# First attention: causal masking of the exponentiated score tiles moved from TensorE to GpSimd

A Trainium2 kernel in raw Bass, reviewed for correctness before it was run.

## The reference

~~~python
import numpy as np
import jax
import jax.numpy as jnp
def _softmax(x, axis=-1):
    return jax.nn.softmax(x, axis=axis)
def _gelu(x):
    return jax.nn.gelu(x, approximate=True)
def _silu(x):
    return jax.nn.silu(x)
def _sigmoid(x):
    return jax.nn.sigmoid(x)
def _layernorm(x, axis=-1, eps=1e-05):
    m = jnp.mean(x, axis=axis, keepdims=True)
    v = jnp.var(x, axis=axis, keepdims=True)
    return (x - m) / jnp.sqrt(v + eps)
def _scatter_add(tgt, idx, src, axis=0):
    return tgt.at[idx].add(src)
def _segment_sum(src, seg, n):
    return jax.ops.segment_sum(src, seg, n)
kernel_name = 'mk_seq_preln_d2_jaxref_r8_9b059a'
def setup_inputs(seed: int=0):
    np.random.seed(seed)
    _w = jnp.asarray
    def _L0_attn_setup():
        import jax, jax.numpy as jnp
        import numpy as np
        B, S, D = (2, 256, 256)
        H = 16
        HD = D // H
        key = jax.random.key(seed)
        k1, k2, k3, k4, k5 = jax.random.split(key, 5)
        x = jax.random.normal(k1, (B, S, D), dtype=jnp.bfloat16)
        W_qkv = (jax.random.normal(k2, (D, 3 * D), dtype=jnp.float32) * (1.0 / np.sqrt(D))).astype(jnp.bfloat16)
        b_qkv = (jax.random.normal(k3, (3 * D,), dtype=jnp.float32) * 0.02).astype(jnp.bfloat16)
        W_out = (jax.random.normal(k4, (D, D), dtype=jnp.float32) * (1.0 / np.sqrt(D))).astype(jnp.bfloat16)
        b_out = (jax.random.normal(k5, (D,), dtype=jnp.float32) * 0.02).astype(jnp.bfloat16)
        return {'x': x, 'W_qkv': W_qkv, 'b_qkv': b_qkv, 'W_out': W_out, 'b_out': b_out}
    _L0_attn_in = _L0_attn_setup()
    def _L0_ffn_setup():
        import jax, jax.numpy as jnp
        import numpy as np
        TOP_K = 2
        key = jax.random.key(seed)
        k1, k2, k3, k4, k5 = jax.random.split(key, 5)
        B, S, H, O, E = (2, 128, 256, 256, 8)
        hidden_states = jax.random.normal(k1, (B, S, H), dtype=jnp.float32)
        router_w = jax.random.normal(k2, (O * E, H), dtype=jnp.float32) * 0.02
        router_b = jnp.zeros((O * E,), dtype=jnp.float32)
        expert_w = jax.random.normal(k3, (E, O, H), dtype=jnp.float32) * 0.02
        expert_b = jnp.zeros((E, O), dtype=jnp.float32)
        return {'hidden_states': hidden_states, 'router_w': router_w, 'router_b': router_b, 'expert_w': expert_w, 'expert_b': expert_b}
    _L0_ffn_in = _L0_ffn_setup()
    def _L1_attn_setup():
        import jax, jax.numpy as jnp
        import numpy as np
        import math
        B, S, H, Dh, Dr, HID, C = (2, 256, 16, 128, 64, 256, 64)
        def _linear(x, w, b):
            return x @ w.T + b
        def _rope(x):
            d = x.shape[-1]
            s = x.shape[2]
            inv_freq = 1.0 / 10000.0 ** (jnp.arange(0, d, 2, dtype=jnp.float32) / d)
            sinusoid = jnp.arange(s, dtype=jnp.float32)[:, None] * inv_freq[None, :]
            sin, cos = (jnp.sin(sinusoid), jnp.cos(sinusoid))
            x1 = x[..., 0::2]
            x2 = x[..., 1::2]
            rot = jnp.stack([x1 * cos - x2 * sin, x1 * sin + x2 * cos], axis=-1)
            return rot.reshape(x.shape)
        key = jax.random.key(seed)
        ks = jax.random.split(key, 9)
        sc = 0.02
        return {'x': jax.random.normal(ks[0], (B, S, HID), jnp.float32), 'd_kv_w': jax.random.normal(ks[1], (C, HID), jnp.float32) * sc, 'd_kv_b': jnp.zeros((C,), jnp.float32), 'u_k_w': jax.random.normal(ks[2], (H * Dh, C), jnp.float32) * sc, 'u_k_b': jnp.zeros((H * Dh,), jnp.float32), 'u_v_w': jax.random.normal(ks[3], (H * Dh, C), jnp.float32) * sc, 'u_v_b': jnp.zeros((H * Dh,), jnp.float32), 'd_q_w': jax.random.normal(ks[4], (C, HID), jnp.float32) * sc, 'd_q_b': jnp.zeros((C,), jnp.float32), 'u_q_w': jax.random.normal(ks[5], (H * Dh, C), jnp.float32) * sc, 'u_q_b': jnp.zeros((H * Dh,), jnp.float32), 'qr_w': jax.random.normal(ks[6], (H * Dr, C), jnp.float32) * sc, 'qr_b': jnp.zeros((H * Dr,), jnp.float32), 'out_w': jax.random.normal(ks[7], (HID, H * Dh), jnp.float32) * sc, 'out_b': jnp.zeros((HID,), jnp.float32)}
    _L1_attn_in = _L1_attn_setup()
    def _L1_ffn_setup():
        import jax, jax.numpy as jnp
        import numpy as np
        HIDDEN = 256
        INTER = 1024
        SCALE = 64.0
        def fwht(x):
            orig_shape = x.shape
            n = orig_shape[-1]
            x = x.reshape(-1, n)
            h = 1
            while h < n:
                x = x.reshape(-1, n // (2 * h), 2, h)
                a, b = (x[:, :, 0, :], x[:, :, 1, :])
                x = jnp.stack([a + b, a - b], axis=2).reshape(-1, n)
                h *= 2
            return (x / jnp.sqrt(jnp.asarray(n, x.dtype))).reshape(orig_shape)
        key = jax.random.key(seed)
        ks = jax.random.split(key, 8)
        inp = jax.random.normal(ks[0], (4, 256, HIDDEN), dtype=jnp.float32)
        SU_ug = jnp.where(jax.random.bernoulli(ks[1], 0.5, (HIDDEN,)), 1.0, -1.0).astype(jnp.float32)
        SU_dp = jnp.where(jax.random.bernoulli(ks[2], 0.5, (INTER,)), 1.0, -1.0).astype(jnp.float32)
        Wscale_ug = jax.random.uniform(ks[3], (2 * INTER,), jnp.float32, 0.5, 1.5)
        Wscale_dp = jax.random.uniform(ks[4], (HIDDEN,), jnp.float32, 0.5, 1.5)
        W_up = jax.random.normal(ks[5], (INTER, HIDDEN), dtype=jnp.float32) * 0.02
        W_gate = jax.random.normal(ks[6], (INTER, HIDDEN), dtype=jnp.float32) * 0.02
        W_down = jax.random.normal(ks[7], (HIDDEN, INTER), dtype=jnp.float32) * 0.02
        return {'input': inp, 'SU_ug': SU_ug, 'SU_dp': SU_dp, 'Wscale_ug': Wscale_ug, 'Wscale_dp': Wscale_dp, 'W_up': W_up, 'W_gate': W_gate, 'W_down': W_down}
    _L1_ffn_in = _L1_ffn_setup()
    _d = {'L0_attn_x': _L0_attn_in['x'], 'L0_attn_W_qkv': _L0_attn_in['W_qkv'], 'L0_attn_b_qkv': _L0_attn_in['b_qkv'], 'L0_attn_W_out': _L0_attn_in['W_out'], 'L0_attn_b_out': _L0_attn_in['b_out'], 'L0_ffn_router_w': _L0_ffn_in['router_w'], 'L0_ffn_router_b': _L0_ffn_in['router_b'], 'L0_ffn_expert_w': _L0_ffn_in['expert_w'], 'L0_ffn_expert_b': _L0_ffn_in['expert_b'], 'L1_attn_d_kv_w': _L1_attn_in['d_kv_w'], 'L1_attn_d_kv_b': _L1_attn_in['d_kv_b'], 'L1_attn_u_k_w': _L1_attn_in['u_k_w'], 'L1_attn_u_k_b': _L1_attn_in['u_k_b'], 'L1_attn_u_v_w': _L1_attn_in['u_v_w'], 'L1_attn_u_v_b': _L1_attn_in['u_v_b'], 'L1_attn_d_q_w': _L1_attn_in['d_q_w'], 'L1_attn_d_q_b': _L1_attn_in['d_q_b'], 'L1_attn_u_q_w': _L1_attn_in['u_q_w'], 'L1_attn_u_q_b': _L1_attn_in['u_q_b'], 'L1_attn_qr_w': _L1_attn_in['qr_w'], 'L1_attn_qr_b': _L1_attn_in['qr_b'], 'L1_attn_out_w': _L1_attn_in['out_w'], 'L1_attn_out_b': _L1_attn_in['out_b'], 'L1_ffn_SU_ug': _L1_ffn_in['SU_ug'], 'L1_ffn_SU_dp': _L1_ffn_in['SU_dp'], 'L1_ffn_Wscale_ug': _L1_ffn_in['Wscale_ug'], 'L1_ffn_Wscale_dp': _L1_ffn_in['Wscale_dp'], 'L1_ffn_W_up': _L1_ffn_in['W_up'], 'L1_ffn_W_gate': _L1_ffn_in['W_gate'], 'L1_ffn_W_down': _L1_ffn_in['W_down']}
    _x0 = _d['L0_attn_x']
    _d['L0_attn_x'] = jax.random.normal(jax.random.fold_in(jax.random.key(seed), 1), (1, 2048, 256), dtype=_x0.dtype)
    del _x0
    return _d
def reference(L0_attn_x, L0_attn_W_qkv, L0_attn_b_qkv, L0_attn_W_out, L0_attn_b_out, L0_ffn_router_w, L0_ffn_router_b, L0_ffn_expert_w, L0_ffn_expert_b, L1_attn_d_kv_w, L1_attn_d_kv_b, L1_attn_u_k_w, L1_attn_u_k_b, L1_attn_u_v_w, L1_attn_u_v_b, L1_attn_d_q_w, L1_attn_d_q_b, L1_attn_u_q_w, L1_attn_u_q_b, L1_attn_qr_w, L1_attn_qr_b, L1_attn_out_w, L1_attn_out_b, L1_ffn_SU_ug, L1_ffn_SU_dp, L1_ffn_Wscale_ug, L1_ffn_Wscale_dp, L1_ffn_W_up, L1_ffn_W_gate, L1_ffn_W_down):
    def _L0_attn_ref(x, W_qkv, b_qkv, W_out, b_out):
        import jax, jax.numpy as jnp
        import numpy as np
        B, S, D = (2, 256, 256)
        H = 16
        HD = D // H
        n_batch, n_tokens, _ = x.shape
        qkv = x @ W_qkv + b_qkv
        q, k, v = jnp.split(qkv, 3, axis=-1)
        q_h = q.reshape(n_batch, n_tokens, H, HD).transpose(0, 2, 1, 3)
        k_h = k.reshape(n_batch, n_tokens, H, HD).transpose(0, 2, 1, 3)
        v_h = v.reshape(n_batch, n_tokens, H, HD).transpose(0, 2, 1, 3)
        scale = jnp.asarray(np.sqrt(HD), dtype=x.dtype)
        coef = jnp.einsum('bhqd,bhkd->bhqk', q_h, k_h) / scale
        causal = jnp.tril(jnp.ones((n_tokens, n_tokens), dtype=bool))
        coef = jnp.where(causal[None, None], coef, jnp.asarray(-jnp.inf, dtype=coef.dtype))
        attn = jax.nn.softmax(coef, axis=-1)
        att_h = jnp.einsum('bhqk,bhkd->bhqd', attn, v_h)
        att = att_h.transpose(0, 2, 1, 3).reshape(n_batch, n_tokens, D)
        return att @ W_out + b_out
    def _L0_ffn_ref(hidden_states, router_w, router_b, expert_w, expert_b):
        import jax, jax.numpy as jnp
        import numpy as np
        TOP_K = 2
        B, S, H = hidden_states.shape
        E, O, _ = expert_w.shape
        T = B * S
        h = hidden_states.reshape(T, H)
        logits = (h @ router_w.T + router_b).reshape(T, O, E)
        probs = jax.nn.softmax(logits.astype(jnp.float32), axis=-1)
        w, sel = jax.lax.top_k(probs, TOP_K)
        w = w / jnp.sum(w, axis=-1, keepdims=True)
        w = w.astype(h.dtype)
        t_idx = jnp.arange(T)[:, None, None]
        c = jnp.zeros((T, E), dtype=h.dtype).at[t_idx, sel].add(w)
        expert_out = jnp.einsum('th,eoh->teo', h, expert_w) + expert_b[None, :, :]
        final = jnp.einsum('te,teo->to', c, expert_out)
        return final.reshape(B, S, O)
    def _L1_attn_ref(x, d_kv_w, d_kv_b, u_k_w, u_k_b, u_v_w, u_v_b, d_q_w, d_q_b, u_q_w, u_q_b, qr_w, qr_b, out_w, out_b):
        import jax, jax.numpy as jnp
        import numpy as np
        import math
        B, S, H, Dh, Dr, HID, C = (2, 256, 16, 128, 64, 256, 64)
        def _linear(x, w, b):
            return x @ w.T + b
        def _rope(x):
            d = x.shape[-1]
            s = x.shape[2]
            inv_freq = 1.0 / 10000.0 ** (jnp.arange(0, d, 2, dtype=jnp.float32) / d)
            sinusoid = jnp.arange(s, dtype=jnp.float32)[:, None] * inv_freq[None, :]
            sin, cos = (jnp.sin(sinusoid), jnp.cos(sinusoid))
            x1 = x[..., 0::2]
            x2 = x[..., 1::2]
            rot = jnp.stack([x1 * cos - x2 * sin, x1 * sin + x2 * cos], axis=-1)
            return rot.reshape(x.shape)
        b, s, _ = x.shape
        kv_c = _linear(x, d_kv_w, d_kv_b)
        k_c = _linear(kv_c, u_k_w, u_k_b).reshape(b, s, H, Dh)
        k_r = _linear(kv_c, qr_w, qr_b).reshape(b, s, H, Dr)
        v = _linear(kv_c, u_v_w, u_v_b).reshape(b, s, H, Dh)
        q_c_lat = _linear(x, d_q_w, d_q_b)
        q_c = _linear(q_c_lat, u_q_w, u_q_b).reshape(b, s, H, Dh)
        q_r = _linear(q_c_lat, qr_w, qr_b).reshape(b, s, H, Dr)
        q_r = _rope(q_r.transpose(0, 2, 1, 3)).transpose(0, 2, 1, 3)
        k_r = _rope(k_r.transpose(0, 2, 1, 3)).transpose(0, 2, 1, 3)
        q = jnp.concatenate([q_c, q_r], axis=-1)
        k = jnp.concatenate([k_c, k_r], axis=-1)
        scale = 1.0 / math.sqrt(Dh + Dr)
        scores = jnp.einsum('bqhd,bkhd->bhqk', q, k) * scale
        probs = jax.nn.softmax(scores, axis=-1)
        ctx = jnp.einsum('bhqk,bkhd->bqhd', probs, v).reshape(b, s, H * Dh)
        return _linear(ctx, out_w, out_b)
    def _L1_ffn_ref(input, SU_ug, SU_dp, Wscale_ug, Wscale_dp, W_up, W_gate, W_down):
        import jax, jax.numpy as jnp
        import numpy as np
        HIDDEN = 256
        INTER = 1024
        SCALE = 64.0
        def fwht(x):
            orig_shape = x.shape
            n = orig_shape[-1]
            x = x.reshape(-1, n)
            h = 1
            while h < n:
                x = x.reshape(-1, n // (2 * h), 2, h)
                a, b = (x[:, :, 0, :], x[:, :, 1, :])
                x = jnp.stack([a + b, a - b], axis=2).reshape(-1, n)
                h *= 2
            return (x / jnp.sqrt(jnp.asarray(n, x.dtype))).reshape(orig_shape)
        n = SU_ug.shape[0]
        x = input.reshape(-1, n)
        x = fwht(x * SU_ug) / SCALE
        x_up = x @ W_up.T * (Wscale_ug[:INTER] * SCALE)
        x_gate = x @ W_gate.T * (Wscale_ug[INTER:] * SCALE)
        x = jax.nn.silu(x_gate) * x_up
        x = fwht(x * SU_dp) / SCALE
        x = x @ W_down.T * (Wscale_dp * SCALE)
        return x.reshape(input.shape)
    x = L0_attn_x
    x = x + _L0_attn_ref(_layernorm(x, axis=-1), L0_attn_W_qkv, L0_attn_b_qkv, L0_attn_W_out, L0_attn_b_out)
    x = x + _L0_ffn_ref(_layernorm(x, axis=-1), L0_ffn_router_w, L0_ffn_router_b, L0_ffn_expert_w, L0_ffn_expert_b)
    x = x + _L1_attn_ref(_layernorm(x, axis=-1), L1_attn_d_kv_w, L1_attn_d_kv_b, L1_attn_u_k_w, L1_attn_u_k_b, L1_attn_u_v_w, L1_attn_u_v_b, L1_attn_d_q_w, L1_attn_d_q_b, L1_attn_u_q_w, L1_attn_u_q_b, L1_attn_qr_w, L1_attn_qr_b, L1_attn_out_w, L1_attn_out_b)
    x = x + _L1_ffn_ref(_layernorm(x, axis=-1), L1_ffn_SU_ug, L1_ffn_SU_dp, L1_ffn_Wscale_ug, L1_ffn_Wscale_dp, L1_ffn_W_up, L1_ffn_W_gate, L1_ffn_W_down)
    return x
_drawn_inputs = setup_inputs
def setup_inputs(seed=0):
    import zlib
    import numpy as np
    out = dict(_drawn_inputs(seed))
    spreads = {'L0_ffn_router_b': (0.0, 0.1),
     'L0_ffn_expert_b': (0.0, 0.1),
     'L1_attn_d_kv_b': (0.0, 0.1),
     'L1_attn_u_k_b': (0.0, 0.1),
     'L1_attn_u_v_b': (0.0, 0.1),
     'L1_attn_d_q_b': (0.0, 0.1),
     'L1_attn_u_q_b': (0.0, 0.1),
     'L1_attn_qr_b': (0.0, 0.1),
     'L1_attn_out_b': (0.0, 0.1)}
    factors = {}
    for name, (base, spread) in spreads.items():
        noise = np.random.default_rng([zlib.crc32(name.encode()), seed]).standard_normal(out[name].shape)
        drawn = base * np.exp(spread * noise) if base else spread * noise
        out[name] = jnp.asarray(drawn.astype(out[name].dtype))
    for name, factor in factors.items():
        out[name] = (out[name] * factor).astype(out[name].dtype)
    return out
~~~

## The kernel before

This version passed the check below.

Parts that the change does not touch are left out, as marked.

~~~python
from contextlib import ExitStack
import concourse.bass as bass
import numpy as np
from concourse import mybir
F32 = mybir.dt.float32
BF16 = mybir.dt.bfloat16
F16 = mybir.dt.float16
F32R = mybir.dt.float32r
ACT = mybir.ActivationFunctionType
ALU = mybir.AluOpType
AX_X = mybir.AxisListType.X
P = 128
BANK = 512
EPS = 1e-5
MASKED = -1e30
class Chain:
    def __init__(self, sem):
        self.sem, self.n = sem, 0
    def next(self):
        self.n += 1
        return self.n
def walked(order):
# ... lines 23 to 28 left out
def decoder_two_layers(nc, x_in, wq0, bq0, wk0, bk0, wv, bv, wout, bout, rwT, ewT, eb3, c_pick,
# ... lines 30 to 32 left out
    T, D = x_in.shape[1], x_in.shape[2]
    NT, KD, NB = T // P, D // P, T // BANK
    NH, HD = 16, 16
    E, O = 8, D
    EO = E * O
    C, DH = 64, 128
    INTER = wupT.shape[1]
    NI = INTER // P
    pe, dve, act, pool, sp = nc.tensor, nc.vector, nc.scalar, nc.gpsimd, nc.sync
    top = ExitStack()
    def sb(ctx, name, shape, dt=F32, side=None):
        return ctx.enter_context(nc.sbuf_tensor(name, shape, dt, side=side))
    def sem(name):
        return top.enter_context(nc.semaphore(name))
    def eight_banks(ctx, use):
        single = [ctx.enter_context(nc.psum_tensor(f"{n}{use}", [P, w * BANK], F32))
# ... lines 49 to 55 left out
    ident = sb(top, "ident", [P, P])
    identb = sb(top, "identb", [P, P], BF16)
    x2 = sb(top, "x2", [P, NT, D])
    rden = sb(top, "rden", [P, 2])
# ... lines 60 to 123 left out
    def first_attention():
        L = ExitStack()
        sb(L, "handed_on", [P, NT * 9])
        norm = norm_tiles(L, 0)
        H = ExitStack()
# ... lines 129 to 132 left out
        maskf = sb(L, "maskf", [P, P])
        maskb = sb(L, "maskb", [P, P], BF16)
        PAIRS, W = NH // 2, HD + 1
        wq_s, wk_s = (sb(L, f"{n}_s", [P, KD, PAIRS + 1, P], BF16) for n in ("wq", "wk"))
# ... lines 137 to 139 left out
        bv_s = sb(L, "bv_s", [P, D], BF16)
        wout_s = sb(L, "wout_s", [P, KD, D], BF16)
        bout_s = sb(L, "bout_s", [P, D], BF16)
        blocks = sb(L, "blocks", [P, 4, P], BF16)
        vtok = sb(L, "vtok", [P, NT, NH, W], BF16)
        wq_p, wk_p = (sb(L, f"{n}_p", [P, KD, P], BF16) for n in ("wq", "wk"))
        b_p = sb(L, "b_p", [P, 2])
        v_p = sb(L, "v_p", [P, 2, NT, 2, W], BF16)
        qA = sb(L, "qA", [P, 2, 2, BANK], BF16)
        kT = sb(L, "kT", [P, 2, T], BF16)
        qB = sb(L, "qB", [P, 2, T], BF16)
        pm = sb(L, "pm", [P, 2, 4, NB])
        nmp = sb(L, "nmp", [P, P], BF16)
        nmT = sb(L, "nmT", [P, 2, P], BF16)
        N = ExitStack()
        rf, ef = (sb(N, n, [P, KD, EO]) for n in ("rf", "ef"))
        N.close()
        M = ExitStack()
        ctx0 = sb(M, "ctx0", [P, NT, D], BF16)
        ctx0T = sb(M, "ctx0T", [P, KD, T], BF16)
        PT = sb(M, "PT0", [P, 2, 4 * 3 * BANK + 10 * P], BF16)
        sums = sb(M, "sums", [P, 2, NT, W])
        rs = sb(M, "rs", [P, 2, NT])
        half = (slice(0, 64), slice(64, P))
        x_loaded = [sem(f"a_loaded_x{g}") for g in range(2)]
        loaded_const, loaded_qk, loaded_v, loaded_out = (sem(f"a_loaded_{n}") for n in ("c", "qk", "v", "o"))
        loaded_e, loaded_b, loaded_r, loaded_pick = (sem(f"a_loaded_{n}") for n in ("e", "b", "r", "p"))
        biased = sem("a_biased")
        var_ready, root_ready, rows_ready = sem("a_var"), sem("a_root"), sem("a_rows")
        turned, by_vector, by_scalar = sem("a_turned"), sem("a_byv"), sem("a_bys")
        v_ready, v_taken = sem("a_v_ready"), sem("a_v_taken")
        staged, valued = sem("a_staged"), sem("a_valued")
        cast_e, cast_r, cast_b = sem("a_cast_e"), sem("a_cast_r"), sem("a_cast_b")
        halved, rested_b = sem("a_halved"), sem("a_rested_b")
        qk_ready, qk_taken = sem("a_qk_ready"), sem("a_qk_taken")
        max_ready, max_taken = sem("a_max_ready"), sem("a_max_taken")
        row_max, shift_turned, shift_taken = sem("a_row_max"), sem("a_shift_turned"), sem("a_shift_taken")
        q_copied, shifted = sem("a_q_copied"), sem("a_shifted")
        score_ready, exp_done = sem("a_score_ready"), sem("a_exp_done")
        pv_done, pv_taken, normed = sem("a_pv_done"), sem("a_pv_taken"), sem("a_normed")
        ct_ready, ct_taken = sem("a_ct_ready"), sem("a_ct_taken")
        out_ready, out_taken = sem("a_out_ready"), sem("a_out_taken")
        HT = NT // 2
        LEAD = 42
        def maxima(pair, c):
            n, after = 0, (pair, c + 1) if c < 3 else (pair + 1, 0)
            pending = (pair, c - 1) if c else (pair - 1, 3)
            for r in range(4):
                for h in range(2):
                    for j in range(c + 1):
                        group = [("max", pair, c, r, h, j)]
                        n += 1
                        if n == 2 and pending[0] >= 0:
                            group.append(("shift", *pending))
                        if n == 3 and after[0] < PAIRS:
                            group.append(("keys", *after))
                        if n == (10 if c else 7) and after[0] < PAIRS:
                            group.append(("queries", *after))
                        if (n, c) == (14, 2) and pair + 1 < PAIRS:
                            group.append(("stage", pair + 1))
                        if n == 8 * (c + 1):
                            group.append(("row_max", pair, c))
                            if (pair, c) == (PAIRS - 1, 3):
                                group.append(("shift", pair, c))
                        yield group
        def weighted(pair, c, h):
            for r in range(3):
                yield [("pv", pair, c, h, r)]
            norm_tiles_of = [("norm", pair, h, 4 * c, 4)] if pair == PAIRS - 1 else [("norm", pair, h, 0, NT)] if c == 3 else []
            yield [("pv", pair, c, h, 3), ("take", pair, c, h)] + norm_tiles_of
        def steps():
            yield ("stage", 0)
            yield ("keys", 0, 0)
            yield ("queries", 0, 0)
            yield ("halve", 0)
            ahead = (group for pair in range(PAIRS) for c in range(4) for group in maxima(pair, c))
            for n in range(LEAD):
                yield from next(ahead)
                if n % 3 == 2 and n // 3 < NT // 2:
# ... lines 219 to 222 left out
            for pair in range(PAIRS):
                yield ("values", pair)
                for c in range(4):
                    for h in range(2):
                        for q in range(2 * c + 2):
                            yield ("exp", pair, c, h, q)
                            yield from next(ahead, ())
                            if q >= 1:
# ... lines 231 to 243 left out
        order = list(steps())
        done = ordinals(order)
        def qk_count(pair, c):
            return done["keys", pair, c] + 2 * done["queries", pair, c]
        def unit(pair, c, h):
            return 8 * pair + 2 * c + h
        def exp_pieces(c, q):
            at = 4 * c * BANK
            if q < 2 * c:
# ... lines 253 to 256 left out
        def exp_width(c, q):
            _, off, r = exp_pieces(c, q)[-1]
            return off + BANK - r * P - exp_pieces(c, q)[0][1]
        def tensor():
            turn_tensor(hA, identb[:, :], BF16, rows_ready, turned, by_vector, by_scalar)
            for (kind, *at), n in walked(order):
                if kind in ("keys", "queries"):
# ... lines 264 to 274 left out
                elif kind == "project":
# ... lines 276 to 279 left out
                        pe.wait_ge(loaded_v, 32)
                    for t in (2 * g, 2 * g + 1):
                        cols = slice((t % 2) * D, (t % 2 + 1) * D)
                        pe.matmul(psO[:, cols], identb[:, :], bv_s[:, :], start=True, stop=False)
                        for k in range(KD):
                            ins = pe.matmul(psO[:, cols], hAT[:, k, t * P:(t + 1) * P], wv_s[:, k, :],
                                            start=False, stop=(k == KD - 1))
                    ins.then_inc(v_ready, 1)
                elif kind == "max":
                    pair, c, r, h, j = at
                    w = BANK if j < c else (r + 1) * P
                    bank = psT[n["max"] % 2]
                    if n["max"] >= 2:
                        pe.wait_ge(max_taken, n["max"] - 1)
                    if (r, h, j) == (0, 0, 0):
                        pe.wait_ge(qk_taken, qk_count(pair, c))
                    ins = pe.matmul(bank[:, 0:w], qA[:, c % 2, h, r * P:(r + 1) * P],
                                    kT[:, pair % 2, j * BANK:j * BANK + w], start=True, stop=(j < c))
                    if j == c:
                        ins = pe.matmul(bank[:, r * P:(r + 1) * P], identb[:, :], maskb[:, :], start=False, stop=True)
                    ins.then_inc(max_ready, 1)
                elif kind == "shift":
                    pair, c = at
                    pe.wait_ge(row_max, done["row_max", pair, c])
                    pe.wait_ge(qk_taken, n["keys"] + 2 * n["queries"])
                    if n["shift"]:
                        pe.wait_ge(shift_taken, n["shift"])
                    pe.transpose(psP[:, :].bitcast(BF16)[:, 0:P], nmp[:, :], identb[:, :]).then_inc(shift_turned, 1)
                elif kind == "exp":
                    pair, c, h, q = at
                    x = 2 * (n["exp"] % 2)
                    if n["exp"] >= 2:
                        pe.wait_ge(exp_done, n["exp"] - 1)
                    pe.wait_ge(shifted, 2 * done["shift", pair, c])
                    pieces = exp_pieces(c, q)
                    first = pieces[0][1]
                    for m, off, r in pieces:
                        w = BANK - r * P
                        bank = psS[:, x * BANK + off - first:x * BANK + off - first + w]
                        diag = m >= 4 * c
                        ins = pe.matmul(bank, kT[:, pair % 2, m * P:(m + 1) * P],
                                        qB[:, h, c * BANK + r * P:(c + 1) * BANK], start=True, stop=not diag)
                        if diag:
                            ins = pe.matmul(bank[:, 0:P], maskb[:, :], identb[:, :], start=False, stop=True)
                    ins.then_inc(score_ready, 1)
                elif kind == "pv":
                    pair, c, h, r = at
                    place = {4 * c: 4 * c * BANK, 4 * c + 1: 4 * c * BANK + BANK - P,
                             4 * c + 2: 4 * c * BANK + BANK + P, 4 * c + 3: 4 * c * BANK + BANK + 2 * P}
                    if r == 0:
                        pe.wait_ge(exp_done, done["exp", pair, c, h, 2 * c + 1])
                        if n["take"]:
                            pe.wait_ge(pv_taken, n["take"])
                        else:
                            pe.wait_ge(v_taken, HT)
                        pe.wait_ge(valued, pair + 1)
                    for m in range(4 * c + r + 1):
                        off = place.get(m, m * BANK) + r * P
                        ins = pe.matmul(psO[:, r * W:(r + 1) * W], PT[:, h, off:off + P], v_p[:, pair % 2, m, h, :],
                                        start=(m == 0), stop=(m == 4 * c + r))
                    if r == 3:
                        ins.then_inc(pv_done, 1)
                elif kind == "end":
                    c, = at
                    pe.wait_ge(max_taken, n["max"])
                    pe.wait_ge(normed, n["norm"])
                    if c == 0:
                        pe.wait_ge(loaded_out, 32)
                        pe.wait_ge(shift_taken, n["shift"])
                        pe.wait_ge(qk_taken, n["keys"] + 2 * n["queries"])
                    else:
                        pe.wait_ge(ct_taken, c)
                    for k in range(KD):
                        for m in range(4):
                            ins = pe.transpose(psTb[0][:, (4 * k + m) * P:(4 * k + m + 1) * P],
                                               ctx0[:, 4 * c + m, k * P:(k + 1) * P], identb[:, :])
                    ins.then_inc(ct_ready, 1)
                    pe.wait_ge(ct_taken, c + 1)
                    for g, bank in enumerate((psP, psT[1])):
                        if c:
                            pe.wait_ge(out_taken, 2 * (c - 1) + g + 1)
                        for a in range(2):
                            t = 4 * c + 2 * g + a
                            cols = slice(a * D, (a + 1) * D)
                            pe.matmul(bank[:, cols], identb[:, :], bout_s[:, :], start=True, stop=False)
                            for k in range(KD):
                                ins = pe.matmul(bank[:, cols], ctx0T[:, k, t * P:(t + 1) * P], wout_s[:, k, :],
                                                start=False, stop=(k == KD - 1))
                        ins.then_inc(out_ready, 1)
        def vector():
# ... lines 370 to 372 left out
            dve.wait_ge(loaded_const, 32)
            dve.tensor_copy(identb[:, :], ident[:, :])
            dve.tensor_copy(maskb[:, :], maskf[:, :]).then_inc(dve_step.sem, 1)
            dve.wait_ge(dve_step.sem, dve_step.next())
            stats, mv, rstd = norm
# ... lines 378 to 401 left out
            for (kind, *at), n in walked(order):
# ... lines 403 to 409 left out
                elif kind == "row_max":
# ... lines 411 to 414 left out
                    dve.tensor_reduce(nmp[:, :].rearrange("p (h c) -> p h c", h=2)[:, :, 32:36],
                                      pm[:, :, :, 0:c + 1], AX_X, ALU.max, negate=True).then_inc(row_max, 1)
                elif kind == "shift":
                    pair, c = at
# ... lines 419 to 422 left out
                    if pair:
                        dve.wait_ge(score_ready, done["exp", pair - 1, c, 1, 2 * c + 1])
                    dve.tensor_copy(qB[:, :, c * BANK:(c + 1) * BANK], qA[:, c % 2, :, :]).then_inc(q_copied, 1)
                elif kind == "norm":
                    pair, h, first, count = at
# ... lines 428 to 450 left out
        def scalar():
# ... lines 452 to 467 left out
            for (kind, *at), n in walked(order):
# ... lines 469 to 490 left out
                elif kind == "keys":
                    pair, c = at
                    act.wait_ge(qk_ready, n["keys"] + n["queries"] + 1)
                    if pair >= 2:
                        act.wait_ge(score_ready, done["exp", pair - 2, 3, 1, 7])
                    act.activation(kT[:, pair % 2, c * BANK:(c + 1) * BANK], psP[:, :], ACT.Identity,
                                   bias=b_p[:, 1:2], scale=1.0).then_inc(qk_taken, 1)
                elif kind == "queries":
# ... lines 499 to 502 left out
                    for h, rows in enumerate(half):
                        act.activation(qA[rows, c % 2, h, :], psP[rows, :], ACT.Identity, bias=b_p[rows, 0:1],
                                       scale=HD ** -0.5).then_inc(qk_taken, 1)
                elif kind == "exp":
                    pair, c, h, q = at
                    x, u = 2 * (n["exp"] % 2), unit(pair, c, h)
                    first, width = exp_pieces(c, q)[0][1], exp_width(c, q)
                    act.wait_ge(score_ready, n["exp"] + 1)
                    if n["exp"] == 0:
                        act.wait_ge(halved, 1)
                    if u >= 2:
                        act.wait_ge(pv_done, u - 1)
                    act.activation(PT[:, h, first:first + width], psS[:, x * BANK:x * BANK + width], ACT.Exp).then_inc(exp_done, 1)
                elif kind == "take":
                    pair, c, h = at
                    act.wait_ge(pv_done, n["take"] + 1)
                    if pair:
                        act.wait_ge(normed, 2 * (pair - 1) + h + 1)
                    act.copy(sums[:, h, 4 * c:4 * c + 4, :], psO[:, 0:4 * W].rearrange("p (r w) -> p r w", w=W)).then_inc(pv_taken, 1)
        def gpsimd():
            for (kind, *at), n in walked(order):
                if kind == "stage":
                    pair, = at
                    if pair == 0:
                        pool.wait_ge(loaded_qk, 5 * 16)
                        pool.wait_ge(biased, 1)
                    if n["keys"]:
                        pool.wait_ge(qk_ready, n["keys"] + n["queries"])
                        pool.wait_ge(qk_taken, n["keys"] + 2 * n["queries"])
                    for dst, src in ((wq_p, wq_s), (wk_p, wk_s)):
                        if pool_step.n:
                            pool.wait_ge(pool_step.sem, pool_step.n)
                        pool.tensor_copy(dst[:, :, :], src[:, :, pair, :]).then_inc(staged, 1)
                        pool.wait_ge(staged, 4 * n["stage"] + (1 if dst is wq_p else 2))
                    pool.tensor_copy(b_p[:, 0:1], bq_f[:, pair:pair + 1]).then_inc(staged, 1)
                    pool.wait_ge(staged, 4 * n["stage"] + 3)
                    pool.tensor_copy(b_p[:, 1:2], bk_f[:, pair:pair + 1]).then_inc(staged, 1)
                    pool.wait_ge(staged, 4 * n["stage"] + 4)
                elif kind == "halve":
                    what, = at
                    if what == 0:
                        pool.wait_ge(cast_e, 1)
                        pool.tensor_tensor(ew2[1][:, :, :], ef[:, :, :], ew2[0][:, :, :].bitcast(F32), ALU.subtract).then_inc(halved, 1)
                    else:
                        pool.wait_ge(cast_r, 1)
                        pool.tensor_tensor(rw2[1][:, :, :], rf[:, :, :], rw2[0][:, :, :].bitcast(F32), ALU.subtract).then_inc(halved, 1)
                    pool.wait_ge(halved, what + 1)
                elif kind == "part":
                    part, = at
                    if part == 2:
                        continue
                    rows = slice(0, 96) if part == 0 else slice(64, 96)
                    pool.wait_ge(cast_b, (1, 3)[part])
                    pool.tensor_tensor(bf[rows, :], bf[rows, :], b3[rows, :], ALU.subtract).then_inc(rested_b, 1)
                    pool.wait_ge(rested_b, part + 1)
                elif kind == "values":
                    pair, = at
                    if n["take"]:
                        pool.wait_ge(pv_done, n["take"])
                    else:
                        pool.wait_ge(v_taken, HT)
                    pool.tensor_copy(v_p[:, pair % 2, :, :, :], vtok[:, :, pair * 2:pair * 2 + 2, :]).then_inc(valued, 1)
                    pool.wait_ge(valued, pair + 1)
                elif kind == "shift":
                    pair, c = at
                    pool.wait_ge(shift_taken, n["shift"] + 1)
                    pool.wait_ge(q_copied, n["shift"] + 1)
                    for h, rows in enumerate((slice(32, 64), slice(96, P))):
                        pool.tensor_tensor(qB[rows, h, c * BANK:(c + 1) * BANK].rearrange("p (r q) -> p r q", r=4),
                                           nmT[rows, c % 2:c % 2 + 1, :].broadcast_to([32, 4, P]), blocks[rows, :, :],
                                           ALU.mult).then_inc(shifted, 1)
                        pool.wait_ge(shifted, 2 * n["shift"] + h + 1)
        def sync():
            sp.dma_start(x1[:, 0:HT, :], x_in[0].rearrange("(t p) d -> p t d", p=P)[:, 0:HT, :]).then_inc(x_loaded[0], 16)
            sp.dma_start(ident[:, :], c_ident).then_inc(loaded_const, 16)
            sp.dma_start(maskf[:, :], c_mask).then_inc(loaded_const, 16)
            for g in range(2):
                sp.wait_ge(x_loaded[g], 16)
            sp.dma_start(ef[:, :, :], ewT.rearrange("(k p) n -> p k n", p=P)).then_inc(loaded_e, 16)
            sp.wait_ge(turned, 4)
            sp.dma_start(bf[:, :], eb3).then_inc(loaded_b, 16)
            sp.dma_start(rf[:, :, :], rwT.rearrange("(k p) n -> p k n", p=P)).then_inc(loaded_r, 16)
            sp.dma_start(pick[:, :, :], c_pick).then_inc(loaded_pick, 16)
            sp.wait_ge(loaded_pick, 16)
        sync()
        scalar()
        vector()
        tensor()
        gpsimd()
        nc.all_engine_barrier()
        M.close()
        L.close()
    first_attention()
    early = ExitStack()
    trig = sb(early, "trig", [P, 2, T], side="right")
# ... lines 598 to 610 left out
    SECOND_LOADS = 19 * 16
# ... lines 612 to 629 left out
    def mixture():
# ... lines 631 to 633 left out
        quad = [banks.enter_context(nc.psum_tensor(f"psE{b}", [P, 4 * BANK], F32)) for b in range(2)]
        psT = [quad[1][:, b * BANK:(b + 1) * BANK] for b in range(2)]
        psTb = [bank.bitcast(BF16) for bank in psT]
        L = ExitStack()
        sb(L, "handed_over", [P, NT * 9])
        hBT = sb(L, "hBT", [P, KD, T], F32R)
        N = ExitStack()
# ... lines 641 to 673 left out
        def tensor():
            turn_tensor(hB, identb[:, :], BF16, rows_ready, turned, by_vector, by_scalar)
            def products(to, t, parts, q, cols):
                for s in range(2):
                    for k in range(KD):
                        pe.matmul(to, hBT[:, k, t * P:(t + 1) * P], parts[s][:, k, cols],
                                  start=(s == 0 and k == 0), stop=False)
                return pe.matmul(to, pick[:, q, :], b3[:, cols], start=False, stop=True)
            def logits(t):
                for j in range(4):
# ... lines 684 to 686 left out
            def shift(t):
                for j in range(4):
                    pe.wait_ge(under_ready, 2 * t + j // 2 + 1)
                    pe.matmul(bank(t, j), out_of[:, :], under[:, 2 * j:2 * j + 2, :],
                              start=False, stop=False, skip_group_check=True)
                    pe.wait_ge(high_ready, t + 1)
                    pe.matmul(bank(t, j), minus[:, :], lse_hi[:, None, :].broadcast_to([P, 2, O]),
                              start=False, stop=False, skip_group_check=True)
                    pe.wait_ge(low_ready, t + 1)
                    pe.matmul(bank(t, j), minus[:, :], lse_lo[:, None, :].broadcast_to([P, 2, O]),
                              start=False, stop=True, skip_group_check=True).then_inc(shifted, 1)
            def experts(t):
                for j in range(4):
# ... lines 700 to 857 left out
    INTO_TAIL = 9
# ... lines 859 to 875 left out
    def second_attention():
        nonlocal psS, psT, psO, psP, psTb, eight
        L = ExitStack()
        SCALE = float(DH + C) ** -0.5
        LIFT = 14.0
        KV_TOP = 1024.0
# ... lines 882 to 891 left out
        KW, ONE, REST = 2 * C + 2, C, C + 2
        kv16 = sb(L, "kv16", [P, NT, KW], F16)
        BT_all = sb(L, "BT", [P, 3, NH // 2, D], BF16)
        BT = [BT_all[:, s, :, :] for s in range(3)]
# ... lines 896 to 901 left out
        HB = 2 * BANK
        eight.close()
        banks = ExitStack()
        psS = banks.enter_context(nc.psum_tensor("psS6", [P, 3, HB], F32))
        psO = banks.enter_context(nc.psum_tensor("psOb", [P, BANK], F32))
        psP = banks.enter_context(nc.psum_tensor("psPb", [P, BANK], F32))
        filled, weights_in = sem("b_filled"), sem("b_weights")
        beta_h = sb(L, "beta_h", [P, 1])
        def place_weights(head):
            done = 9 * head
            for r in range(2):
                for w, src in ((wr_hi[r], qr_hi[r]), (wr_lo[r], qr_lo[r])):
                    for rows in (rotary, latent):
                        pool.tensor_copy(w[rows, rows], src[rows, head, :]).then_inc(weights_in, 1)
                        done += 1
                        pool.wait_ge(weights_in, done)
        def prepare():
            N = ExitStack()
# ... lines 920 to 928 left out
            PER = NT // NB
# ... lines 930 to 937 left out
            unit_ready, kv_scaled, kv_ready, kv_high = sem("l_unit"), sem("l_kv_scaled"), sem("l_kv"), sem("l_kv_high")
            cleared, bt_high, bt_rest, bt_mid = sem("l_cleared"), sem("l_bt_high"), sem("l_bt_rest"), sem("l_bt_mid")
            qr_low, bt_low, offset = sem("l_qr_low"), sem("l_bt_low"), sem("l_offset")
            def tensor():
                pe.wait_ge(second_loaded, SECOND_LOADS)
                for g in range(8):
# ... lines 944 to 946 left out
                    for s in range(2):
                        h = 4 * m + 2 * s + odd
                        ins = pe.matmul(six[g % 4][0:C, s * D:(s + 1) * D], uv_s[:, h, :], outw_s[:, h, :], start=True, stop=True)
                    ins.then_inc(bt_ready, 1)
                for g in range(2):
                    for m in range(8):
                        ins = pe.matmul(six[4 + g][0:C, m * C:(m + 1) * C], uq_s[:, 8 * g + m, :], uk_s[:, 8 * g + m, :],
                                        start=True, stop=True)
                    ins.then_inc(fold_ready, 1)
                def turn(j):
# ... lines 957 to 987 left out
                for h in range(NH):
                    ins = pe.matmul(psP[0:C, D + h:D + h + 1], uk_s[:, h, :], bq_s[:, h:h + 1], start=True, stop=True)
                ins.then_inc(small_ready, 1)
                pe.wait_ge(cleared, 1)
                pe.wait_ge(kv_scaled, 1)
                for g in range(NB):
# ... lines 994 to 997 left out
            def vector():
# ... lines 999 to 1031 left out
                def latent_rest(j):
# ... lines 1033 to 1036 left out
                    dve.tensor_reduce(top_kv[latent, j:j + 1], lat_hi[latent, cols].bitcast(F32), AX_X, ALU.max,
                                      apply_absolute_value=True).then_inc(dve_step.sem, 1)
                    dve_step.next()
                def query_rest(r):
# ... lines 1041 to 1129 left out
            def gpsimd():
                pool.memset(kv16[:, :, ONE:ONE + 1], 1.0)
                pool.memset(kv16[:, :, ONE + 1:REST], 0.0).then_inc(pool_step.sem, 1)
                pool.wait_ge(pool_step.sem, pool_step.next())
                pool.memset(kvs[rotary, :], 0.0).then_inc(cleared, 1)
                pool.wait_ge(cleared, 1)
                for j in range(NB):
                    cols = slice(j * BANK, (j + 1) * BANK)
# ... lines 1138 to 1163 left out
        G = ExitStack()
# ... lines 1165 to 1169 left out
        QS, RING = 5, 4
        BATCH, LATER = 4, 9
# ... lines 1172 to 1188 left out
        folded, rested = sem("b_folded"), sem("b_rested")
        score_ready, half_min, shift_ready, exp_done = sem("b_score"), sem("b_half_min"), sem("b_shift"), sem("b_exp")
        high_done, low_done = sem("b_high"), sem("b_low")
        landed = [sem(f"b_landed{s}") for s in range(RING)]
# ... lines 1193 to 1203 left out
        Q = BANK // P
        TILES = NH * NT
# ... lines 1206 to 1240 left out
        def out_bank(n):
            if not in_tail(n):
                return psO[:, BANK // 2:BANK]
            q = n - (TILES - INTO_TAIL)
# ... lines 1245 to 1267 left out
        def tensor():
            def project(head, piece):
# ... lines 1270 to 1278 left out
                if kind < 2:
                    pe.matmul(bank, wr_lo[kind][:, :], lat_hi[:, cols], start=True, stop=False)
                    pe.matmul(bank, wr_hi[kind][:, :], lat_lo[:, cols], start=False, stop=False)
                    pe.matmul(bank, wr_hi[kind][:, :], lat_hi[:, cols], start=False, stop=True).then_inc(piece_ready, 1)
                else:
                    fl2, fh2 = (w[:, head:head + 2, :].rearrange("p a n -> p (a n)") for w in (fold_lo, fold_hi))
                    pe.matmul(bank, fl2, lat_hi[0:C, cols], start=True, stop=False)
                    pe.matmul(bank, fh2, lat_lo[0:C, cols], start=False, stop=False)
                    pe.matmul(bank, fh2, lat_hi[0:C, cols], start=False, stop=True).then_inc(piece_ready, 1)
            def scores(n, g):
                if n >= TILES:
# ... lines 1290 to 1293 left out
                if 2 * n + g >= 3:
                    pe.wait_ge(exp_done, 2 * n + g - 2)
                if head == 0 and i % 4 == 0 and g == 0:
                    pe.wait_ge(rests_done, i // 4 + 1)
# ... lines 1298 to 1308 left out
                for m in range(2):
                    bank = psS[:, (2 * n + g) % 3, m * BANK:(m + 1) * BANK]
                    k = slice((2 * g + m) * BANK, (2 * g + m + 1) * BANK)
                    pe.matmul(bank, q_lo[:, slot, q], k_hi[b][:, k], start=True, stop=False)
                    pe.matmul(bank, q_hi[:, slot, q], k_lo[b][:, k], start=False, stop=False)
                    ins = pe.matmul(bank, q_hi[:, slot, q], k_hi[b][:, k], start=False, stop=True)
                ins.then_inc(score_ready, 1)
            def context(n, g):
                if not 0 <= n < TILES:
                    return
                s = half_at(n, g)
# ... lines 1320 to 1325 left out
                for m in range(HB // P):
                    block = g * (HB // P) + m
                    pe.matmul(psO[:, 0:KW], partsT[:, s, 0, m, :], kv16[:, block, :], start=(block == 0), stop=False)
                    ins = pe.matmul(psO[:, 0:REST], partsT[:, s, 1, m, :], kv16[:, block, 0:REST],
                                    start=False, stop=(block == NT - 1))
                ins.then_inc(pv_done, 1)
            def spread(i):
                u, k, c = spread_out[i]
                if i == 0:
                    pe.wait_ge(up_loaded, 16 * len(spread_out))
                    pe.wait_ge(small_loaded, 5 * 16)
                if unit_places[i] is not None:
                    pe.wait_ge(exp_done, 2 * TILES - (2, 1, 0)[(unit_places[i][0] - 2) % 3])
                if i == 7:
                    pe.wait_ge(up_low, 1)
# ... lines 1341 to 1344 left out
            def output(n):
                if not has_output(n):
                    return
                b, place = batch(n), n % BATCH
# ... lines 1349 to 1369 left out
            for n in range(TILES + 2):
                scores(n + 1, 0)
                scores(n + 1, 1)
                if n < TILES and piece_at(n) is not None:
                    project(n // NT + 1, piece_at(n))
                context(n - 2, 0)
# ... lines 1376 to 1379 left out
            for kind, *at in order:
# ... lines 1381 to 1407 left out
                elif kind == "weights":
                    pe.wait_ge(butterflied, 2 * len(halvings))
                    pe.wait_ge(tail_added, INTO_TAIL)
                    for i in range(NI):
                        if i >= 2:
                            pe.wait_ge(down_taken, i - 1)
                        pe.matmul((psO, psP)[i % 2][:, 0:D], had[:, 0, :], last[:, i, :],
                                  start=True, stop=True).then_inc(down_ready, 1)
                elif kind == "down":
                    c, = at
# ... lines 1418 to 1427 left out
        def vector():
# ... lines 1429 to 1451 left out
            def whole_min(n):
# ... lines 1453 to 1455 left out
                if n >= 2:
                    dve.wait_ge(exp_done, 2 * n - 2)
                dve.tensor_scalar(shift[:, n % 2:n % 2 + 1], lows[:, n % 2, 0:1], lows[:, n % 2, 1:2],
                                  LIFT * float(np.log(2.0)), ALU.min, ALU.add).then_inc(shift_ready, 1)
# ... lines 1460 to 1465 left out
            def invert(n):
                if not 0 <= n < TILES:
                    return
                dve.wait_ge(pv_done, 2 * n + 2)
                if has_output(n + 2 - LATER) and not in_tail(n + 2 - LATER):
                    dve.wait_ge(out_ready, outputs(n + 2 - LATER) + 1)
                if n >= 2:
# ... lines 1473 to 1535 left out
            for n in range(TILES + 2):
# ... lines 1537 to 1539 left out
                whole_min(n + 1)
                if n < TILES and piece_at(n) is not None:
                    (rotate, rotate, rest)[piece_at(n) % 3](n // NT + 1, piece_at(n))
                invert(n - 2)
# ... lines 1544 to 1595 left out
        def scalar():
# ... lines 1597 to 1616 left out
            def exponential(n, g):
# ... lines 1618 to 1623 left out
                act.activation(prob[:, g, :], psS[:, (2 * n + g) % 3, :], ACT.Exp, bias=shift[:, n % 2:n % 2 + 1],
                               scale=-1.0).then_inc(exp_done, 1)
            def high(n, g):
                if n >= TILES:
                    return
                s = half_at(n, g)
                act.wait_ge(exp_done, 2 * n + g + 1)
                if turns(n, g) > 1:
                    act.wait_ge(landed[s], 16 * (turns(n, g) - 1))
                act.copy(parts[:, s, 0, :], prob[:, g, :]).then_inc(high_done, 1)
            def normalise(n):
                if not 0 <= n < TILES:
                    return
                act.wait_ge(inverted, n + 1)
# ... lines 1638 to 1647 left out
            def take_output(n):
                if not has_output(n) or in_tail(n):
                    return
                act.wait_ge(out_ready, outputs(n) + 1)
# ... lines 1652 to 1668 left out
            for n in range(TILES + 3):
# ... lines 1670 to 1677 left out
                if ahead and n % NT in (4, 7, 10, 13):
                    round_keys(n // NT + 1, n % NT // 3 - 1)
                if ahead and piece_at(n) is not None and piece_at(n) % 3 == 2:
                    fold(n // NT + 1, piece_at(n), 2 * (n + 1))
                high(n, 1)
# ... lines 1683 to 1857 left out
def kernel(**inputs):
# ... lines 1859 to 1862 left out
    T, D = a["L0_attn_x"].shape[1:]
    NH, HD, C, DH, E = 16, 16, 64, 128, 8
# ... lines 1865 to 1922 left out
    for name, v in lay.items():
        v = np.ascontiguousarray(v)
        arrays[f"in_{name}"] = v
        args.append(nc.dram_tensor(f"in_{name}", v.shape, mybir.dt.from_np(v.dtype), kind="ExternalInput").ap())
    out = nc.dram_tensor("out_x", (1, T, D), F32, kind="ExternalOutput").ap()
# ... lines 1928 to 1931 left out
~~~

## The change

The first attention stage used to mask each diagonal score block with an extra matmul that added -1e30 in PSUM before the exponential. This version drops those matmuls, lets ScalarE exponentiate the raw blocks, and has GpSimd zero the entries with key above query in place in `PT` with `affine_select`. A new semaphore `cleared` counts the four diagonal blocks of each (pair, chunk, head) unit. The weighted-sum matmuls wait on it instead of on `exp_done`, which takes work off TensorE.

~~~diff
--- before.py
+++ after.py
@@ -175,8 +175,9 @@
         max_ready, max_taken = sem("a_max_ready"), sem("a_max_taken")
         row_max, shift_turned, shift_taken = sem("a_row_max"), sem("a_shift_turned"), sem("a_shift_taken")
         q_copied, shifted = sem("a_q_copied"), sem("a_shifted")
         score_ready, exp_done = sem("a_score_ready"), sem("a_exp_done")
+        cleared = sem("a_cleared")
         pv_done, pv_taken, normed = sem("a_pv_done"), sem("a_pv_taken"), sem("a_normed")
         ct_ready, ct_taken = sem("a_ct_ready"), sem("a_ct_taken")
         out_ready, out_taken = sem("a_out_ready"), sem("a_out_taken")
         HT = NT // 2
@@ -315,20 +316,17 @@
                     first = pieces[0][1]
                     for m, off, r in pieces:
                         w = BANK - r * P
                         bank = psS[:, x * BANK + off - first:x * BANK + off - first + w]
-                        diag = m >= 4 * c
                         ins = pe.matmul(bank, kT[:, pair % 2, m * P:(m + 1) * P],
-                                        qB[:, h, c * BANK + r * P:(c + 1) * BANK], start=True, stop=not diag)
-                        if diag:
-                            ins = pe.matmul(bank[:, 0:P], maskb[:, :], identb[:, :], start=False, stop=True)
+                                        qB[:, h, c * BANK + r * P:(c + 1) * BANK], start=True, stop=True)
                     ins.then_inc(score_ready, 1)
                 elif kind == "pv":
                     pair, c, h, r = at
                     place = {4 * c: 4 * c * BANK, 4 * c + 1: 4 * c * BANK + BANK - P,
                              4 * c + 2: 4 * c * BANK + BANK + P, 4 * c + 3: 4 * c * BANK + BANK + 2 * P}
                     if r == 0:
-                        pe.wait_ge(exp_done, done["exp", pair, c, h, 2 * c + 1])
+                        pe.wait_ge(cleared, 4 * unit(pair, c, h) + 4)
                         if n["take"]:
                             pe.wait_ge(pv_taken, n["take"])
                         else:
                             pe.wait_ge(v_taken, HT)
@@ -554,8 +552,17 @@
                     rows = slice(0, 96) if part == 0 else slice(64, 96)
                     pool.wait_ge(cast_b, (1, 3)[part])
                     pool.tensor_tensor(bf[rows, :], bf[rows, :], b3[rows, :], ALU.subtract).then_inc(rested_b, 1)
                     pool.wait_ge(rested_b, part + 1)
+                elif kind == "exp":
+                    pair, c, h, q = at
+                    if q >= 2 * c:
+                        pool.wait_ge(exp_done, n["exp"] + 1)
+                        for m, off, _ in exp_pieces(c, q):
+                            block = PT[:, h, off:off + P]
+                            pool.affine_select(out=block, in_=block, pattern=[[1, P]], compare_op=ALU.is_ge, fill=0.0,
+                                               base=0, channel_multiplier=-1).then_inc(cleared, 1)
+                            pool.wait_ge(cleared, 4 * unit(pair, c, h) + m - 4 * c + 1)
                 elif kind == "values":
                     pair, = at
                     if n["take"]:
                         pool.wait_ge(pv_done, n["take"])
~~~

## The check

The check is the build for the chip, then a run in the instruction-level simulator with its race detector on. The run must end, and the outputs must be finite and agree with the reference within bounds. The ways it can end:

A. it passes
B. a data race: two accesses to the same memory (SBUF, PSUM or DRAM) that nothing orders, a PSUM bank conflict among them
C. a semaphore race: a wait that different increments can meet, or an increment or clear that is not ordered with a wait and can change what the wait sees
D. deadlock or hang: instructions wait on each other for ever, whether the build finds the cycle, the simulator stops, or the run times out
E. NaN or inf turns up in an output or on the way
F. wrong values: finite, but they differ from the reference by more than the check allows
G. a read of memory that was never written or still holds another tile's data, or an access out of bounds
H. the build refuses the kernel: no space, an operand or instruction that the hardware rules do not allow, or a check of the builder such as low-precision accumulation
I. the chip stops the program with an error

## The review, before the run

**Mask orientation.** The score matmul has `kT` as its stationary operand, so `PT` holds keys on partitions and queries along the free dimension. `pattern=[[1, P]]` with `channel_multiplier=-1` gives y - p. `is_ge` keeps y >= p, that is query >= key, and fills the rest with 0. The removed matmul added `maskb` transposed, which is the same triangle. The row-maximum path still uses `maskb` untransposed.

**Which columns.** From `place`, the pieces of chunk c start at `at`, `at+512`, `at+896` and `at+1152`, with widths 512, 384, 256 and 128. They total 1280 = 10*P, which matches the size of `PT`. Piece m = 4c+r begins at query tile r, so its first P columns are the diagonal block. `PT[:, h, off:off+P]` is that block, and it is also what the matmul with r = m-4c reads at `place + r*P`. Only q = 2c and 2c+1 hold diagonal pieces, and `if q >= 2 * c` selects them.

**Counts on `cleared`.** Units run in the order pair, c, h, so `unit` rises by one each time. Each unit makes 2+2 increments, and the self-waits are 4u+1 to 4u+4. TensorE waits for 4u+4 at r == 0. The total is 64*4 = 256, below the 320 that `exp_done` already reaches. Only GpSimd increments it.

**ScalarE to GpSimd.** `pool.wait_ge(exp_done, n["exp"] + 1)` uses the same ordinal as ScalarE's `score_ready` wait, so this exponential has finished. Later exponentials of this unit write other columns, and those of the next unit write the other head.

**Loss of the direct `exp_done` wait.** The fourth clear of a unit follows GpSimd's wait for exponential 2c+1, the unit's last. All earlier ScalarE writes to that unit, including the full blocks, are therefore ordered before TensorE's read through `cleared`.

**Reuse of `PT`.** Unit u+2 overwrites the same head. ScalarE waits for `pv_done` >= u+1, which needs the matmuls of unit u, and those waited for `cleared`. GpSimd's read and write are ordered before the overwrite. `ef` shares this memory, because `N` closes before `M` opens. The first exponential still waits for `halved`, so GpSimd's read of `ef` is over.

**Deadlock.** GpSimd now stops at exponential steps, so its later `shift`, `stage` and `values` work can be delayed. TensorE, DVE, ScalarE and GpSimd walk one `order`, and its new wait is on TensorE and ScalarE work of the same step. A `shift` precedes the exponentials of its chunk: counted in maxima with the lead of 42 and about two per exponential, the shift of pair 0's chunk 3 falls near 82 and its exponentials near 90. The DVE wait in `shift` on the previous pair's `score_ready` also points backwards (for pair 1's chunk 3, about 120 against 162). `values` waits only for `project` and `pv` steps already passed. No cycle appears in the visible lines.

**PSUM.** Each piece is now one `start=True, stop=True` matmul. Two pieces sharing a bank use disjoint columns, and nothing accumulates. Bank reuse is still held by `exp_done`.

**Numerics.** Masked entries are now exponentiated relative to the causal maximum and can exceed 1. With normalised x and weights scaled by 1/16, scores have a spread near 1, so an excess of about 12 gives roughly 1.6e5. That is finite in bf16 and is overwritten with 0 before use. Overflow would need an excess near 88. The denominator comes from the extra column of `v_p`, read through the same zeroed blocks.

**Hardware rules.** GpSimd touches only SBUF, in-place bf16 with matching shapes, over all 128 partitions. One semaphore is added; the total is not fully visible.

**Least trusted place.** The elided interleaving in `steps()` deserves the least trust, because GpSimd's new blocking relies on every wait pointing to an earlier step.

A 87%, B 3%, C 1%, D 3%, E 1%, F 2%, G 1%, H 2%, I 0%

Forecast: A

## The result

The version passed the check. It also gave the right result on a Trainium2 chip.

## An earlier try

An earlier version of this change failed with a data race:

~~~text
RaceCondition: Serialization hazard (Pool instruction with Q7 core 2 reading SBUF partitions 32-47 then Pool instruction with Q7 core 0 reading SBUF partitions 32-47): the earlier instruction is Pool instruction #29 and engine Pool is only synchronized with Pool instructions through #25 when the current instruction issues; two Q7 cores both reading, or both writing, the same 16 SBUF partitions at the same time can corrupt data and hang the Pool engine (seen on trn2 hardware). Make the Pool engine wait for the earlier instruction's completion before it issues the current one.
Earlier instruction:
I-9179 :  PL TensorScalarAffineSelect out=[dt.bfloat16@PT0_set+8576:[[14848, 128], [1, 128]]] in=[R[Pool_zero], dt.bfloat16@PT0_set+8576:[[14848, 128], [1, 128]]] base=0 pattern=[[1, 128]] channel_multiplier=-1 compare_op=AluOpType.is_ge fill_value=nan  update:S[a_cleared]++1
Current instruction:
I-9182 :  PL TensorTensor wait:S[a_q_copied]>=3 out=[dt.bfloat16@qB_set+132096:[[4096, 32], [1, 512]]] in=[dt.bfloat16@nmT_set+8192:[[256, 32], [0, 4], [1, 128]], dt.bfloat16@blocks_set+16384:[[512, 32], [1, 512]]] op=AluOpType.mult  update:S[a_shifted]++1
~~~

From that version to this one:

~~~diff
--- before.py
+++ after.py
@@ -555,18 +555,19 @@
                     pool.wait_ge(rested_b, part + 1)
                 elif kind == "exp":
                     pair, c, h, q = at
                     if q >= 2 * c:
                         pool.wait_ge(exp_done, n["exp"] + 1)
                         for m, off, _ in exp_pieces(c, q):
                             block = PT[:, h, off:off + P]
                             pool.affine_select(out=block, in_=block, pattern=[[1, P]], compare_op=ALU.is_ge, fill=0.0,
                                                base=0, channel_multiplier=-1).then_inc(cleared, 1)
+                            pool.wait_ge(cleared, 4 * unit(pair, c, h) + m - 4 * c + 1)
                 elif kind == "values":
                     pair, = at
                     if n["take"]:
                         pool.wait_ge(pv_done, n["take"])
                     else:
                         pool.wait_ge(v_taken, HT)
                     pool.tensor_copy(v_p[:, pair % 2, :, :, :], vtok[:, :, pair * 2:pair * 2 + 2, :]).then_inc(valued, 1)
                     pool.wait_ge(valued, pair + 1)
                 elif kind == "shift":
~~~

## Which parts matter

Each of these was run through the same check:

- the change without its part at lines 319 to 323 (from `diag = m >= 4 * c`) of the kernel before: passed the check
- the change without its part at lines 330 to 330 (from `pe.wait_ge(exp_done, done["exp", pair, c, h, 2 * c + 1])`) of the kernel before: failed with a data race ("RaceCondition: Single-core race (core 0) / READ(PT0) without proper synchronization with prior op WRITE(PT0) which is Pool instruction #22, but this READ is only synchronized with Pool instructions through #21. / Prior Instruction I-9169 :  PL TensorScalarAffineSelect wait:S[a_exp_done]>=1 out=[dt.bfloat16@PT0_set:[[14848, 128], [1, 128]]] in=[R[Pool_zero], dt.bfloat16@PT0_set:[[14848, 128], [1, 128]]] base=0 pattern=[[1, 128]] channel_multiplier=-1 compare_op=AluOpType.is_ge fill_value=nan  update:S[a_cleared]++1")
- the change without its part at lines 558 to 558 (from `elif kind == "values":`) of the kernel before: deadlocked ("DeadlockException: Deadlock detected! / simulate(): machine quiescent with 7 timeline(s) still parked — deadlock: /   core 0 I-135: parked on SemWait { wait: SyncWait { sync_type: semaphore, id: 141, ant_name: Some("a_pv_done"), wait_mode: sem_ge_imm, wait_value: Some(1), wait_reg: None }, receive_overhead_ns: 8 }")

## Why

The new stage is a chain from ScalarE to GpSimd to TensorE over `PT`. It holds because each link waits for the one before it, and GpSimd also waits for itself.

**GpSimd against itself.** This is the riskiest place, and the earlier try decides it. That version lacked `pool.wait_ge(cleared, 4 * unit(pair, c, h) + m - 4 * c + 1)` and failed with a serialization hazard.

The offsets in the message locate it. A row of `PT` has 14848 elements, so head 1 starts at 7424, and 8576 - 7424 = 1152. That is where piece m = 3 of chunk 0 starts, so the earlier instruction is the last clear of unit (0, 0, 1). In `qB`, 132096 - 32*4096 = 1024, which is head 0 of chunk 2. With its wait on `a_q_copied` >= 3, the third shift, that is the first `tensor_tensor` of the shift for pair 0, chunk 2.

The clear spans 128 partitions, so by the message Q7 core 2 reads partitions 32 to 47. The shift's operand starts at partition 32, and core 0 reads those same rows. The two touch different tensors, so a check of data dependencies finds nothing. The overlap in partitions is the fault. GpSimd had only been synchronized through #25, while the clear was #29. The added wait closes the gap after every block. Its value is exact: four blocks per unit, with m - 4c running from 0 to 3.

**GpSimd to TensorE.** `pe.wait_ge(cleared, 4 * unit(pair, c, h) + 4)` holds the weighted sum until all four diagonal blocks are cleared. With the old `exp_done` wait put back, the run failed with a data race. The message names a read of `PT` synchronized only through Pool #21, while the prior write, Pool #22, is the clear at offset 0, the first block. The reading instruction is not printed; by the code it is a weighted-sum matmul. The old wait orders ScalarE's write but says nothing about the second writer.

**ScalarE to GpSimd.** `pool.wait_ge(exp_done, n["exp"] + 1)` orders each clear after its exponential. The unit's fourth clear follows its last exponential, 2c+1, so `cleared` covers the full blocks too. Removing this wait alone was not run.

**Supply of `cleared`.** With the GpSimd branch left out, the run deadlocked. In code order, TensorE's first `pv` waits for `cleared` to reach 4, and nothing increments it. So `ins.then_inc(pv_done, 1)` is never reached. The one printed timeline is parked on `a_pv_done` >= 1. In the visible code that value fits ScalarE's `take` of unit 0 or its exponential of unit 2. The message does not say which, and it prints one of seven parked timelines.

**Values.** Keys lie on partitions and queries along the free dimension, so `pattern=[[1, P]]` with `channel_multiplier=-1` and `is_ge` keeps query >= key. The version that passed has no other mask on this path, so the clear alone gives the triangle. With the mask matmuls kept, the run passed as well. Their removal is therefore not needed for correctness, and masking twice does no harm.

**What is not settled.** The `halved` wait that guards `ef`, which shares the memory of `M`, was not tested by removal. The run without the GpSimd branch left both masks out, but it deadlocked and so shows nothing about the values. How large the masked entries become before they are zeroed was not printed; the pass shows only that this input stayed within bounds.

## On a chip

The version also gave the right result on a Trainium2 chip, so nothing it depends on visibly failed in that run. One good run does not bound timing-dependent faults: the tool message says that the Q7 overlap of the earlier try can corrupt data and hang the Pool engine, and the skill page "GPSIMD Engine Reference" says that consecutive Pool instructions are no barrier between the cores. That the self-wait closes this gap rests on the code and the passing check.

## The review in hindsight

The forecast was right. The step that decided it was following `cleared` through both ends: GpSimd clears only after the exponential, and TensorE reads only after the fourth clear. The run with the old `exp_done` wait confirms that the second half is needed, and the run without the branch shows that nothing else supplies `cleared`. The first half was not tested by removal. The deadlock argument also held.

There is one real gap. The review writes "the self-waits are 4u+1 to 4u+4" and treats them only as arithmetic. It never says what they protect, and its hardware-rules paragraph checks dtype, shape and memory space but not overlap between Q7 cores. The code shows the need: the `shift` branch works on `slice(32, 64)` and `slice(96, P)` while the clear covers all 128 partitions, and every other branch of that `gpsimd()` that issues an instruction already waits for its completion. Had the wait been missing, the review as written had no step that would have caught it, and the 3% on a data race would have been misplaced. It named the elided `steps()` as the place to trust least, but the earlier try failed for want of a wait in the new branch itself, against the `shift` branch that follows it.

## What to carry to other kernels

When work moves to GpSimd, check each new instruction against the GpSimd instructions before and after it that no completion wait separates from it, even if they touch different tensors: a 128-partition operation followed by one that starts at another partition can put two Q7 cores on the same 16 partitions. A wait on the earlier instruction's completion or an explicit drain is what orders them. When a second engine starts rewriting a buffer in place, check that every consumer waits for the last writer, that this wait also covers the earlier writers, and that the next overwrite of the buffer is ordered after the rewrite.
